# A change to a kernel

A Trainium2 kernel in raw Bass. Each change is traced through the code before it is run; then its result is given, and at the end why.

## The inputs

From the reference program:

~~~python
kernel_name = 'mk_xattn_ffn_d1_seqx_r4_f5fc03'
~~~

The reference program's inputs, by name, type and shape:

~~~text
x: float32 [8, 256, 512]
ctx_2048: float32 [8, 256, 512]
L0_xattn_Wi: float32 [1536, 16]
L0_xattn_bi: float32 [16]
L0_xattn_Wf: float32 [1536, 16]
L0_xattn_bf: float32 [16]
L0_xattn_ln_scale: float32 [512]
L0_ffn_gate_up_packed: int32 [2816, 64]
L0_ffn_gate_up_scales: float16 [4, 2816]
L0_ffn_down_packed: int32 [512, 176]
L0_ffn_down_scales: float16 [11, 512]
~~~

## The kernel

This version passes the check below. Parts that the changes do not touch are left out, as marked.

~~~python
from contextlib import ExitStack
import concourse.bass as bass
from concourse import mybir
F32 = mybir.dt.float32
F16 = mybir.dt.float16
I32 = mybir.dt.int32
ALU = mybir.AluOpType
ACT = mybir.ActivationFunctionType
AX = mybir.AxisListType
P = 128
B, S, E, NH = 8, 256, 512, 16
DH = E // NH
PAIRS = B // 2
TT = 2 * S // P
KT = E // P
HG = P // DH
# ... lines 17 to 24 stand in the diff
EPS_LN = 1e-5
EPS = 1e-6
FP4_SCALE = 16384.0
SIGN_MASK = 0x80008000 - (1 << 32)
MAGN_MASK = 0x0E000E00
VAR_MAX = 1e38
RSQRT_START = float(0x5F3759DF)
GROWS = DH + NH
GSIDE = 64
TDEEP = 4
SCORES_AT = tuple(2 * u + 1 for u in range(UNITS))
SCORES = {h: u for u, h in enumerate(SCORES_AT)}
EXPS = {h - 2: u for u, h in enumerate(SCORES_AT) if u}
MASKS = EXPS
VALUES = {h + 1: u for u, h in enumerate(SCORES_AT)}
READ_O = {h + 2: u for u, h in enumerate(SCORES_AT)}
# ... lines 41 to 49 stand in the diff
    def start(self, p):
        if self.per is None and self.n:
# ... lines 52 to 57 left out
    def wait(self):
        self.eng.wait_ge(self.sem, self.base + self.n)
# ... lines 60 to 66 stand in the diff
    out_pairs = out.rearrange("(p b) (c q) d -> p q (b c) d", b=2, q=P)
    negm_dram = nc.dram_tensor("negm_dram", (2 * NH, S), F32, kind="Internal").ap()
    es = ExitStack()
    with es:
        def sb(name, shape, dt=F32):
            return es.enter_context(nc.sbuf_tensor(name, shape, dt))
# ... lines 73 to 79 stand in the diff
        w_gate = sb("w_gate", [P, 3 * KT, GROWS])
# ... lines 81 to 89 stand in the diff
        tok = sb("tok", [P, TT, NH, DH + 1])
        xT = sb("xT", [P, 2 * KT, TT * P])
        v_sb = sb("v_sb", [P, TT, NH, DH + 1])
# ... lines 93 to 98 left out
        decay = sb("decay", [P, 2, NH])
        yT = sb("yT", [P, 2, KT, TT * P], F16)
        ffn = sb("ffn", [P, 8, TT * P])
        th = sb("th", [P, 2, TT * P])
        hT = sb("hT", [P, FT, TT * P])
        ts = sb("ts", [P, TDEEP, 2, TT * P])
        gates = negm[0:NH, 0].rearrange("q h s -> q (h s)").rearrange("q (g s) -> q g s", g=2)
        am = negm[0:NH, 1].rearrange("q h s -> q (h s)").rearrange("q (g s) -> q g s", g=2)
        lf = negm[0:NH, 2:4].rearrange("q u h s -> q (u h s)").rearrange("q (g s) -> q g s", g=4)
        nm = sb("nm", [NH, TT * P])
        aT = sb("aT", [P, 2, 2 * NH])
        floor = sb("floor", [P, 2, 2, NH])
# ... lines 111 to 115 left out
        vmean = sb("vmean", [P, 2, TT * NH])
        hn = sb("hn", [P, 4, TT * NH])
        hr = sb("hr", [P, TT * NH])
# ... lines 119 to 138 stand in the diff
            "p (g d) -> p g d", d=DH)
        pf = es.enter_context(nc.psum_tensor("pf", [P, 4, 512], F32))
        pq = es.enter_context(nc.psum_tensor("pq", [P, 3, 512], F32))
# ... lines 142 to 147 left out
        def bank(q, h, g):
            if spare(q, h):
                return pq[:, g] if g < 3 else po[:]
            return pf[:, g]
# ... lines 152 to 158 stand in the diff
        s_ctxT = sem("s_ctxT")
        s_res = sem("s_res")
        s_nm = sem("s_nm")
        s_negm = [sem(f"s_negm{i}") for i in range(4)]
# ... lines 163 to 176 stand in the diff
        dve_g2 = sem("dve_g2")
        dve_p = sem("dve_p")
# ... lines 179 to 184 left out
        xT_done = sem("xT_done")
# ... lines 186 to 230 left out
        def take_wait(eng):
            eng.sem_inc(waits_taken, 1)
        block = es.enter_context(nc.Block())
        @block.sync
        def _(sp):
            def load_ctx(p):
                if not (isinstance(p, int) and p == 0):
                    sp.wait_ge(st_done, UNITS * p)
                    take_wait(sp)
                    sp.wait_ge(v_ready, TT * p)
                sp.dma_start(ctx_sb[:], ctx_pairs[p]).then_inc(s_ctx, 16)
            def load_ctxT(p):
                if not (isinstance(p, int) and p == 0):
                    sp.wait_ge(qk_done, UNITS * p)
                for k in range(KT):
                    sp.dma_start(xT[:, KT + k].rearrange("q (b s) -> q b s", b=2), ctxT_pairs[p][:, k]
                                 ).then_inc(s_ctxT, 16)
# ... lines 248 to 255 stand in the diff
            def keep_residual(q):
                sp.wait_ge(yn_ready, q + 1)
                take_wait(sp)
                sp.wait_ge(x1_ready, 4 * q + 4)
                take_wait(sp)
                sp.dma_start(x_res[:], x_sb[:]).then_inc(s_res, 16)
                sp.wait_ge(s_res, 16 * q + 16)
                take_wait(sp)
            def spread_negm(p):
                sp.wait_ge(nm_ready, p + 1)
                take_wait(sp)
                if not (isinstance(p, int) and p == 0):
                    sp.wait_ge(exp_done, 2 * UNITS * p)
                sp.dma_start(negm_dram.rearrange("(b h) s -> h b s", b=2),
                             nm[:].rearrange("h (b s) -> h b s", b=2)).then_inc(s_nm, 16)
                sp.wait_ge(s_nm, 16 * p + 16)
                take_wait(sp)
                load_units(range(1))
                sp.wait_ge(back_done, p + 1)
                take_wait(sp)
                load_units(range(1, 4))
            def late_negm(p):
                for u in range(4, UNITS):
                    sp.wait_ge(exp_done, 2 * UNITS * p + 2 * u - 6)
# ... lines 280 to 287 left out
            def store(q, tiles):
                for tt in tiles:
                    sp.wait_ge(o_ready, TT * q + tt + 1)
                    sp.dma_start(out_pairs[q][:, tt], x_res[:, tt]).then_inc(s_out, 16)
                if tt == TT - 1:
                    sp.wait_ge(s_out, 16 * TT * q + 16 * TT)
                    take_wait(sp)
            def iteration(p, q, n):
                if q is not None:
                    keep_residual(q)
                if p is not None:
# ... lines 299 to 302 left out
                    if n is not None:
                        load_ctx(n)
                        load_ctxT(n)
                if n is not None and q is not None:
                    load_xg(n, q)
                if n is not None:
                    spread_negm(n)
# ... lines 310 to 331 stand in the diff
            iteration(None, PAIRS - 1, None)
        @block.gpsimd
        def _(pool):
            def setup():
                pool.memset(ident[:], 0.0).then_inc(const_ready, 1)
                pool.wait_ge(const_ready, 1)
# ... lines 338 to 357 stand in the diff
            def centre_v(p):
                if p > 0:
# ... lines 360 to 365 left out
                for tt in range(TT):
                    m = vmean[:, 1, tt * NH:(tt + 1) * NH].unsqueeze(2).to_broadcast([P, NH, DH])
# ... lines 368 to 370 left out
            def mask(p, u):
                for half in range(2):
                    pool.wait_ge(exp_done, 2 * UNITS * p + 2 * u + 1 + half)
                    take_wait(pool)
                    d = dmat[:, u % 2, half].rearrange("q k h s -> q (k h) s")
# ... lines 376 to 381 left out
                for half in range(2):
                    pool.wait_ge(mask_done, 2 * UNITS * p + 2 * u + 1 + half)
                    pool.tensor_tensor(vw[:, u % 2, 2 * half:2 * half + 2],
                                       v_sb[:, 2 * b, hg * HG + 2 * half:hg * HG + 2 * half + 2, :],
                                       dmat[:, u % 2, half, 0, :, P - 1:P].to_broadcast([P, 2, DH + 1]), ALU.mult
# ... lines 387 to 393 stand in the diff
                    pool.tensor_tensor(o, o, ln_row[:].rearrange("q (h d) -> q h d", d=DH), ALU.mult
                                       ).then_inc(ols_ready, 1)
            def residual1(p):
                pool.wait_ge(s_x, 16 * p + 16)
                for tt in range(TT):
                    pool.wait_ge(oscaled, TT * p + tt + 1)
                    xt = x_sb[:, tt].rearrange("q (h d) -> q h d", d=DH)
# ... lines 401 to 404 left out
            def sum_t(q, h):
                pool.wait_ge(t_ready, 4 * FT * q + 2 * h + 2)
                pool.wait_ge(acc_ready, 4 * FT * q + 2 * h + 2)
                acc = ffn[:, 4 + 2 * (h % 2) + h // 2 % 2]
                pool.tensor_tensor(acc, acc, ts[:, h % TDEEP, 1], ALU.add).then_inc(tsum_ready, 1)
# ... lines 410 to 414 left out
            def down_scale(q, tt):
                pool.wait_ge(ss_ready, TT * q + tt + 1)
                c = slice(tt, tt + 1)
                pool.tensor_scalar(ms[:, c], ssq[:, c], 1.0 / E, EPS, ALU.mult, ALU.add).then_inc(ms_ready, 1)
                pool.wait_ge(ms_ready, TT * q + tt + 1)
                pool.tensor_tensor(yr[:, c], ms[:, c], neghalf[:, c], ALU.pow).then_inc(yr_ready, 1)
            def residual2(q, tt):
                pool.wait_ge(y_scaled, TT * q + tt + 1)
                pool.wait_ge(s_res, 16 * q + 16)
                pool.tensor_tensor(x_res[:, tt], x_res[:, tt], th[:, 1], ALU.add).then_inc(o_ready, 1)
# ... lines 425 to 473 left out
        def _(act):
            chain = Chain(act, act_g)
            def read_xT(p):
                for m in range(KT):
                    act.wait_ge(xT_done, KT * p + m + 1)
# ... lines 479 to 481 left out
                    act.activation(xT[:, m], pq[:, m % 2], ACT.Copy).then_inc(xT_read, 1)
# ... lines 483 to 496 left out
            def exps(p, u, half):
# ... lines 498 to 505 left out
                for hh in range(HG // 2):
                    h = 2 * half + hh
                    bh = b * NH + hg * HG + h
                    for c in range(BLKS):
                        last = act.activation(dmat[:, u % 2, half, c, hh], negm[:, u % 4, h, c * P:(c + 1) * P],
                                              ACT.Exp, bias=aT[:, c, bh:bh + 1])
                last.then_inc(exp_done, 1)
            def read_o(p, u):
                hg, b = u // 2, u % 2
                act.wait_ge(pv_done, UNITS * p + u + 1)
                act.activation(tok[:, 2 * b:2 * b + 2, hg * HG:(hg + 1) * HG, :].rearrange(
                                   "q c h d -> q c (h d)"),
                               po[:, 0:2 * HG * (DH + 1)].rearrange("q (c n) -> q c n", c=2),
                               ACT.Copy).then_inc(o_read, 1)
# ... lines 520 to 525 left out
            def read_yT(p):
                for n in range(KT):
# ... lines 528 to 530 left out
                    act.activation(yT[:, 0, n], bank_y(p, n), ACT.Copy).then_inc(yh_ready, 1)
            def scale_t(q, h):
# ... lines 533 to 535 left out
                for g in range(2):
                    act.wait_ge(pu_done, 8 * FT * q + 4 * h + g + 1)
                    act.activation(ts[:, h % TDEEP, g], bank(q, h, g), ACT.Copy,
                                   scale=gu_scale[:, g * GU + o:g * GU + o + 1]).then_inc(t_ready, 1)
            def tanh(q, j):
# ... lines 541 to 543 left out
                elif j == 1 and q:
                    act.wait_ge(o_ready, TT * q)
                act.activation(th[:, j % 2], ffn[:, 4 + j % 2], ACT.Tanh, scale=0.5).then_inc(th_ready, 1)
            def down_squares(q, tt):
# ... lines 548 to 552 left out
                act.activation(th[:, 0], pf[:, tt], ACT.Square, accum_out=ssq[:, tt:tt + 1]
                               ).then_inc(ss_ready, 1)
            def down_scaled(q, tt):
                act.wait_ge(yr_ready, TT * q + tt + 1)
                if tt > 0:
# ... lines 558 to 588 stand in the diff
                        read_o(p, READ_O[h])
                    if q is not None:
# ... lines 591 to 625 left out
                if q is not None:
                    down_squares(q, 3)
# ... lines 628 to 634 stand in the diff
            iteration(0, None, 1)
            for p in range(1, PAIRS - 1):
# ... lines 637 to 640 left out
        def _(pe):
            def turn_x(p):
# ... lines 643 to 649 left out
                for m in range(KT):
                    if m >= 2:
                        pe.wait_ge(xT_read, KT * p + m - 1)
                    for tt in range(TT):
                        last = pe.transpose(pq[:, m % 2, tt * P:(tt + 1) * P], xg[:, tt, m * P:(m + 1) * P],
                                            ident[:])
                    last.then_inc(xT_done, 1)
            def gate_sums(p):
# ... lines 658 to 663 left out
                for k in range(KT):
                    for side in range(2):
                        r = side * GSIDE
                        last = pe.matmul(pm[r:r + GROWS, :], w_gate[:, side * KT + k], xT[:, side * KT + k],
                                         start=(k == 0), stop=(k == KT - 1))
                last.then_inc(g_done, 1)
            def turn_back(p):
# ... lines 671 to 674 left out
                for w in range(2):
                    for c in range(2):
                        for b in range(2):
                            k = (2 * (2 * w + c) + b) * NH
                            last = pe.transpose(pm[:, k:k + NH], am[:, w, b * S + c * P:b * S + (c + 1) * P],
                                                ident[0:NH, 0:NH])
                for b in range(2):
                    last = pe.transpose(pm[:, (8 + b) * NH:(9 + b) * NH], lf[:, 0, b * S + P:(b + 1) * S],
                                        ident[0:NH, 0:NH])
                last.then_inc(back_done, 1)
            def scores(p, q, u, hh):
# ... lines 686 to 697 left out
                for blk in range(BLKS):
                    t0 = b * S + blk * P
                    for half in range(2):
                        r = slice((2 * half + hh) * DH, (2 * half + hh + 1) * DH)
                        c = (blk * 2 + hh) * P
                        last = pe.matmul(pq[:, 2 * half, c:c + P], xT[r, KT + hg, t0:t0 + P],
                                         xT[r, hg, t0:t0 + P], start=True, stop=True)
                last.then_inc(qk_done if hh else qk_half, 1)
# ... lines 706 to 715 left out
            def values(p, q, u):
# ... lines 717 to 725 left out
                for half in range(2):
                    pe.wait_ge(prod_done, 2 * UNITS * p + 2 * u + 1 + half)
# ... lines 728 to 737 left out
            def turn_y(p):
# ... lines 739 to 748 left out
                for n in range(KT):
                    for tt in range(TT):
                        last = pe.transpose(bank_y(p, n)[:, tt * P:(tt + 1) * P],
                                            yn[:, tt, n * P:(n + 1) * P], ident[:])
                    last.then_inc(yT_done, 1)
            def ffn_up(q, h):
# ... lines 755 to 767 left out
                for g in range(KT):
# ... lines 769 to 777 left out
                    for part in range(2):
                        last = pe.matmul(bank(q, h, g), gu_val[:, h // 2 + h % 2 * FT, g], yT[:, part, g],
                                         start=(part == 0), stop=(part == 1))
                    last.then_inc(pu_done, 1)
            def down(q, tt, js):
# ... lines 783 to 786 left out
                for j in js:
                    if tt == 0:
                        pe.wait_ge(h_ready, FT * q + j + 1)
                    last = pe.matmul(pf[:, tt], hT[:, j, tt * P:(tt + 1) * P], w_down[:, j],
# ... lines 791 to 835 stand in the diff
                        if h in VALUES:
# ... lines 837 to 844 left out
                if q is not None:
                    down(q, 0, range(FT))
                    down(q, 1, range(FT))
# ... lines 848 to 850 left out
                if q is not None:
                    down(q, 2, range(FT))
                if p is not None:
                    turn_y(p)
                if q is not None:
                    down(q, 3, range(FT - 3))
                if n is not None:
# ... lines 858 to 870 stand in the diff
            iteration(None, PAIRS - 1, None)
        @block.vector
        def _(dve):
# ... lines 874 to 888 left out
            def norm1(p):
                dve.wait_ge(rstd1_ready, p + 1)
                for tt in range(TT):
                    last = dve.tensor_scalar(xg[:, tt], xg[:, tt], mv[:, 0, tt, 0:1], rs[:, 0, tt:tt + 1],
                                             ALU.subtract, ALU.mult)
                last.then_inc(xn_ready, 1)
            def v_means(p):
# ... lines 896 to 898 left out
                dve.tensor_scalar(vmean[:, 1], vmean[:, 0], -1.0 / DH, None, ALU.mult).then_inc(vmean_ready, 1)
            def gate_rows(p):
# ... lines 901 to 907 stand in the diff
                g2.link(dve.tensor_tensor(gates[:, 1], pm[f2, :], gates[:, 1], ALU.add))
                dve.scalar_tensor_tensor(lf[:, 0], gates[:, 1], -1.0, gates[:, 1], ALU.mult, ALU.max
                                         ).then_inc(absf_ready, 1)
                g2.link(dve.tensor_scalar(gates[:, 0], pm[0:NH, :], bias_col[0:NH], None, ALU.add))
                g2.link(dve.tensor_tensor(gates[:, 0], pm[GSIDE:GSIDE + NH, :], gates[:, 0], ALU.add))
            def scans(p):
                dve.wait_ge(softp_ready, p + 1)
                g2.link(dve.scalar_tensor_tensor(lf[:, 3], gates[:, 1], 0.0, lf[:, 2], ALU.min, ALU.subtract))
                batches = slice(0, S), slice(S, 2 * S)
# ... lines 917 to 919 left out
                ins = dve.tensor_tensor(am[:, 0], gates[:, 0], lf[:, 1], ALU.subtract)
# ... lines 921 to 928 left out
                dve.tensor_scalar(nm[:], lf[:, 2], -1.0, None, ALU.mult).then_inc(nm_ready, 1)
# ... lines 930 to 937 left out
            def read_a(p):
                dve.wait_ge(back_done, p + 1)
                dve.tensor_copy(aT[:].rearrange("q c n -> q (c n)"), pm[:, 0:4 * NH]).then_inc(aT_ready, 1)
# ... lines 941 to 949 left out
            def keep_state(p, u):
                dve.wait_ge(st_done, UNITS * p + u + 1)
                dve.tensor_tensor(state[:, u % 2], pq[:, 1, 0:HG * (DH + 1)].rearrange(
                    "q (h d) -> q h d", h=HG), own_rows[:], ALU.mult).then_inc(state_ready, 1)
            def later_part(p, u):
# ... lines 955 to 958 left out
                dve.tensor_tensor(later[:, u % 2], pq[:, 1, HG * (DH + 1):2 * HG * (DH + 1)].rearrange(
                                      "q (h d) -> q h d", h=HG),
                                  decay[:, b, hg * HG:(hg + 1) * HG].unsqueeze(2).to_broadcast(
                                      [P, HG, DH + 1]), ALU.mult).then_inc(later_ready, 1)
# ... lines 963 to 972 left out
            def head_scale(p):
# ... lines 974 to 990 left out
                for _ in range(3):
                    link(dve.tensor_tensor(hn[:, 0], hr[:], hr[:], ALU.mult))
                    link(dve.scalar_tensor_tensor(hn[:, 1], hn[:, 0], -0.5, hn[:, 3], ALU.mult, ALU.mult))
                    link(dve.scalar_tensor_tensor(hr[:], hn[:, 1], 1.5, hr[:], ALU.add, ALU.mult))
                for tt in range(TT):
                    dve.wait_ge(ols_ready, TT * p + tt + 1)
                    o = tok[:, tt, :, 0:DH]
                    r = hr[:, tt * NH:(tt + 1) * NH].unsqueeze(2).to_broadcast([P, NH, DH])
                    dve.tensor_tensor(o, o, r, ALU.mult).then_inc(oscaled, 1)
            def norm2_sums(p):
                for tt in range(TT):
                    dve.wait_ge(x1_ready, TT * p + tt + 1)
                    stats(po_steps, x_sb[:, tt], 1, tt)
                po_steps.wait()
                dve.tensor_scalar(vv[:, 1], mv[:, 1, :, 1], EPS_LN, None, ALU.add).then_inc(var2_ready, 1)
            def norm2(p):
# ... lines 1007 to 1014 stand in the diff
                for n in range(KT):
# ... lines 1016 to 1018 left out
            def ffn_up(q, h, p, u):
                j, w = h // 2, h % 2
                o = j + w * FT
                acc = ffn[:, 4 + 2 * w + j % 2]
# ... lines 1023 to 1028 left out
                dve.scalar_tensor_tensor(acc, bank(q, h, 2), gu_scale[:, 2 * GU + o:2 * GU + o + 1],
                                         ts[:, h % TDEEP, 0], ALU.mult, ALU.add).then_inc(acc_ready, 1)
                dve.wait_ge(pu_done, 8 * FT * q + 4 * h + 4)
                dve.wait_ge(acc_ready, 4 * FT * q + 2 * h + 1)
                dve.scalar_tensor_tensor(acc, bank(q, h, 3), gu_scale[:, 3 * GU + o:3 * GU + o + 1],
                                         acc, ALU.mult, ALU.add).then_inc(acc_ready, 1)
# ... lines 1035 to 1037 left out
            def gate(q, j):
                dve.wait_ge(th_ready, FT * q + j + 1)
                dve.scalar_tensor_tensor(th[:, j % 2], th[:, j % 2], 1.0, ffn[:, 4 + j % 2],
                                         ALU.add, ALU.mult).then_inc(gg_ready, 1)
            def last_down(q, tt):
                dve.wait_ge(yr_ready, TT * q + tt + 1)
                dve.wait_ge(s_res, 16 * q + 16)
                dve.scalar_tensor_tensor(x_res[:, tt], pf[:, tt], yr[:, tt:tt + 1], x_res[:, tt],
                                         ALU.mult, ALU.add).then_inc(o_ready, 1)
            own = [0]
            def step(ins):
# ... lines 1049 to 1095 stand in the diff
                    if u is not None and q is None:
                        products(p, u, range(BLKS))
                        keep_state(p, u)
                    if q is not None:
# ... lines 1100 to 1107 stand in the diff
                        add_later(p, ADD[h])
                    if q is None and 11 <= h < 11 + TT:
# ... lines 1110 to 1112 left out
                if q is None:
# ... lines 1114 to 1117 left out
                    gate_rows(n)
# ... lines 1119 to 1134 left out
                if n is not None:
                    gate_rows(n)
# ... lines 1137 to 1143 left out
                if n is not None:
                    read_a(n)
# ... lines 1146 to 1167 stand in the diff
    from concourse import mybir as _mybir
# ... lines 1169 to 1175 stand in the diff
        args.append(nc.dram_tensor(f"in_{name}", a.shape, _mybir.dt.from_np(a.dtype), kind="ExternalInput").ap())
    args.append(nc.dram_tensor("out_0", (B, S, E), F32, kind="ExternalOutput").ap())
    xattn_ffn(nc, *args)
    r = _run(nc, [arrays], core_ids=[0])
    return r.results[0]["out_0"]
~~~

## The check

Each version is built for the chip and then run in the instruction-level simulator with its race detector on. The run must end, and the outputs must be finite and agree with the reference within bounds. A version can fail by a data race, a semaphore race, a deadlock, NaN or inf, wrong values, a read of memory that it has not written, or a refusal by the build. The simulator fills memory that was never written with NaN and refuses most reads of bytes that still belong to an earlier tile.

## Change 1, to the kernel above

~~~diff
--- before.py
+++ after.py
@@ -17,8 +17,12 @@
 I = 1408
 FT = I // P
 GU = 2 * FT
-NW = E // 8
-DW = I // 8
+HALF = P // 2
+GROW = GU * KT
+MW = HALF // 2
+QROW = GROW // 4
+CHUNK = QROW * MW
+OW = E // 4
 BLKS = 2
 UNITS = 2 * KT
 PX = 1024.0
@@ -41,9 +45,13 @@
 ADD = {h + 2: u for u, h in enumerate(SCORES_AT)}
 SQUARES = {SCORES_AT[-2] + 3: 0, SCORES_AT[-1] + 3: 1}
 SPARE = 19
-GU_PREP = {0: range(5), 1: range(5, 7), 2: range(7, 9), 3: range(9, FT)}
-DN_PREP = {6: range(4), 7: range(4, 8), 8: range(8, FT)}
-DN_WORDS_AT = 2
+UP_CHUNKS = 8
+UP_FIRST = 4
+DOWN_CHUNKS = 4
+DOWN_PARTS = (range(4), range(4, 8), range(8, FT))
+WORDS_AT = {1 + i: i for i in range(UP_CHUNKS - UP_FIRST + DOWN_CHUNKS)}
+PARTS_AT = {9: 0, 10: 1, 11: 2}
+CONVERT_AT = {2 * i + 2: i for i in range(8)}
 class Chain:
     def __init__(self, eng, sem):
         self.eng, self.sem, self.per, self.n, self.base = eng, sem, None, 0, 0
@@ -60,7 +68,7 @@
     def link(self, ins):
         self.inc(ins)
         self.wait()
-def xattn_ffn(nc, x, ctx, ctxT, Wi, bi, Wf, bf, ln_scale, gu_packed, gu_scales, dn_packed, dn_scales, out):
+def xattn_ffn(nc, x, ctx, ctxT, w_gates, b_gates, ln_scale, gu_bytes, gu_scales, dn_bytes, dn_scales, out):
     x_pairs = x.rearrange("(p b) (c q) d -> p q (b c) d", b=2, q=P)
     ctx_pairs = ctx.rearrange("(p b) (c q) d -> p q (b c) d", b=2, q=P)
     ctxT_pairs = ctxT.rearrange("(p b) (k q) s -> p q k b s", b=2, q=P)
@@ -73,7 +81,7 @@
         def sem(name):
             return es.enter_context(nc.semaphore(name))
         ident = sb("ident", [P, P])
-        ident16 = sb("ident16", [P, P], F16)
+        shifts = sb("shifts", [P, 2], I32)
         neghalf = sb("neghalf", [P, TT])
         bias_col = sb("bias_col", [GROWS, 1])
         ln_row = sb("ln_row", [P, E])
@@ -81,9 +89,7 @@
         gu_val = sb("gu_val", [P, GU, KT, P], F16)
         w_down = sb("w_down", [P, FT, E])
         gu_scale = sb("gu_scale", [P, KT * GU])
-        dn_scale = sb("dn_scale", [P, FT * KT])
-        sc_raw = sb("sc_raw", [KT * GU, P], F16)
-        dsc_raw = sb("dsc_raw", [FT * KT, P], F16)
+        sc_raw = sb("sc_raw", [P, KT * GU], F16)
         x_sb = sb("x_sb", [P, TT, E])
         x_res = sb("x_res", [P, TT, E])
         ctx_sb = sb("ctx_sb", [P, TT, E])
@@ -119,20 +125,20 @@
         ssq = sb("ssq", [P, TT])
         ms = sb("ms", [P, TT])
         yr = sb("yr", [P, TT])
-        gu_words = x_res[:].rearrange("p a b -> p (a b)").bitcast(I32)[:, 0:GU * NW].rearrange(
-            "p (o w) -> p o w", o=GU)
-        dn_words = th[:].rearrange("p a b -> p (a b)").bitcast(I32)[:, 0:KT * DW].rearrange(
-            "p (o w) -> p o w", o=KT)
+        gu_words = ts[:].rearrange("p a b c -> p (a b c)").bitcast(I32)[:, 0:GROW * MW].rearrange(
+            "p (o w) -> p o w", w=MW)
+        dn_words = x_res[:].rearrange("p a b -> p (a b)").bitcast(I32)[:, 0:FT * OW].rearrange(
+            "p (o w) -> p o w", w=MW)
         bits = yT[:].rearrange("p a b c -> p (a b c)").bitcast(I32)
         gu_bits = hT[:].rearrange("p a b -> p (a b)").bitcast(I32).rearrange(
-            "p (o w i) -> p o w i", o=GU, i=4)
-        gu_fp4 = hT[:].rearrange("p a b -> p (a b)").bitcast(F16).rearrange(
-            "p (o k) -> p o k", o=GU)
-        dn_bits = ffn[:].rearrange("p a b -> p (a b)").bitcast(I32)[:, 0:KT * 4 * DW].rearrange(
-            "p (o w i) -> p o w i", o=KT, i=4)
-        dn_fp4 = ffn[:].rearrange("p a b -> p (a b)").bitcast(F16)[:, 0:KT * I].rearrange(
-            "p (o g w i h) -> p o i g w h", o=KT, g=FT, i=4, h=2)
-        dn_f32 = hT[:].rearrange("p a b -> p (a b)").rearrange("p (o k) -> p o k", o=KT)
+            "p (o i w) -> p o i w", i=2, w=MW)
+        gu_fp4 = hT[:].rearrange("p a b -> p (a b)").bitcast(F16).rearrange("p (o k) -> p o k", k=P)
+        dn_bits = ts[:].rearrange("p a b c -> p (a b c)").bitcast(I32)[:, 0:2 * FT * OW].rearrange(
+            "p (o i w) -> p o i w", i=2, w=MW)
+        dn_fp4 = ts[:].rearrange("p a b c -> p (a b c)").bitcast(F16)[:, 0:FT * E].rearrange(
+            "p (j e) -> p j e", e=E)
+        dn_scale = [ffn[:, 4:8].rearrange("p a b -> p (a b)").bitcast(F16).rearrange("p (j e) -> p j e", e=E),
+                    th[:].rearrange("p a b -> p (a b)").bitcast(F16).rearrange("p (j e) -> p j e", e=E)]
         xg = ffn[:, 0:TT]
         yn = tok[:].rearrange("p a b c -> p a (b c)")[:, :, 0:E]
         osq = dmat[:].rearrange("p a r b c d -> p (a r b c d)")[:, 0:TT * E].rearrange(
@@ -152,7 +158,11 @@
         def bank_y(p, n):
             return po[:] if n == 2 else pq[:, min(n, 2)]
         s_const = sem("s_const")
-        s_words = sem("s_words")
+        s_ln = sem("s_ln")
+        s_scales = sem("s_scales")
+        s_up = sem("s_up")
+        s_down = sem("s_down")
+        s_dsc = sem("s_dsc")
         s_x = sem("s_x")
         s_xg = sem("s_xg")
         s_ctx = sem("s_ctx")
@@ -163,14 +173,11 @@
         s_out = sem("s_out")
         const_ready = sem("const_ready")
         wg_ready = sem("wg_ready")
-        sc_done = sem("sc_done")
         sc_ready = sem("sc_ready")
         fp4_ready = sem("fp4_ready")
-        gut_done = sem("gut_done")
-        gut_read = sem("gut_read")
-        dn32_ready = sem("dn32_ready")
-        dnt_done = sem("dnt_done")
-        dnt_read = sem("dnt_read")
+        dn4_ready = sem("dn4_ready")
+        gu_ready = sem("gu_ready")
+        wd_ready = sem("wd_ready")
         waits_taken = sem("waits_taken")
         dve_w = sem("dve_w")
         dve_g1 = sem("dve_g1")
@@ -248,8 +255,6 @@
             def load_xg(p, q):
                 if p > 0:
                     sp.wait_ge(xT_done, KT * p)
-                if q is None and p > 0:
-                    sp.wait_ge(dn32_ready, 4 * KT)
                 sp.dma_start(xg, x_pairs[p]).then_inc(s_xg, 16)
             def load_x(p):
                 sp.dma_start(x_sb[:], x_pairs[p]).then_inc(s_x, 16)
@@ -310,22 +315,23 @@
                 if q is not None:
                     store(q, range(TT))
             load_xg(0, None)
+            sp.dma_start(w_gate[:], w_gates).then_inc(s_const, 16)
+            sp.dma_start(bias_col[:], b_gates).then_inc(s_const, 16)
+            load_ctxT(0)
+            for half in range(2):
+                sp.dma_start(gu_words[half * HALF:(half + 1) * HALF].rearrange("p o w -> p (o w)"), gu_bytes
+                             ).then_inc(s_up, 16)
+            sp.dma_start(sc_raw[:], gu_scales).then_inc(s_scales, 16)
             load_ctx(0)
-            load_ctxT(0)
-            for i, w in enumerate((Wi, Wf)):
-                sp.dma_start(w_gate[:, :, i * DH:i * DH + NH], w.rearrange("(k q) h -> q k h", q=P)
-                             ).then_inc(s_const, 16)
-            for i, v in enumerate((bi, bf)):
-                sp.dma_start(bias_col[i * DH:i * DH + NH], v.rearrange("(h o) -> h o", o=1)
-                             ).then_inc(s_const, 16)
-            sp.dma_start(ln_row[:], ln_scale.partition_broadcast(P)).then_inc(s_const, 16)
-            sp.dma_start(sc_raw[:], gu_scales.rearrange("g (o q) -> (g o) q", q=P)).then_inc(s_const, 16)
-            sp.dma_start(dsc_raw[:], dn_scales.rearrange("g (o q) -> (g o) q", q=P)).then_inc(s_const, 16)
-            sp.dma_start(gu_words, gu_packed.rearrange("(o q) w -> q o w", q=P)).then_inc(s_words, 16)
-            sp.dma_start(dn_words, dn_packed.rearrange("(o q) w -> q o w", q=P)).then_inc(s_words, 16)
+            for half in range(2):
+                sp.dma_start(dn_words[half * HALF:(half + 1) * HALF].rearrange("p o w -> p (o w)"), dn_bytes
+                             ).then_inc(s_down, 16)
+            sp.dma_start(dn_scale[0], dn_scales[0:8].partition_broadcast(P)).then_inc(s_dsc, 16)
+            sp.dma_start(dn_scale[1][:, 0:FT - 8], dn_scales[8:FT].partition_broadcast(P)).then_inc(s_dsc, 16)
+            sp.dma_start(ln_row[:], ln_scale.partition_broadcast(P)).then_inc(s_ln, 16)
             spread_negm(0)
             iteration(0, None, 1)
-            sp.wait_ge(fp4_ready, 3)
+            sp.wait_ge(dn4_ready, DOWN_CHUNKS)
             for p in range(1, PAIRS - 1):
                 iteration(p, p - 1, p + 1)
             iteration(PAIRS - 1, PAIRS - 2, None)
@@ -338,20 +344,18 @@
                 pool.affine_select(out=ident[:], in_=ident[:], compare_op=ALU.not_equal, fill=1.0, base=0,
                                    pattern=[[-1, P]], channel_multiplier=1).then_inc(const_ready, 1)
                 pool.wait_ge(const_ready, 2)
-                pool.tensor_copy(ident16[:], ident[:]).then_inc(const_ready, 1)
                 pool.memset(neghalf[:], -0.5).then_inc(const_ready, 1)
                 pool.memset(v_sb[:, :, :, DH:DH + 1], 1.0).then_inc(const_ready, 1)
-                pool.memset(w_gate[:, :, NH:DH], 0.0).then_inc(const_ready, 1)
                 pool.memset(own_rows[:], float(DH) ** -0.5).then_inc(const_ready, 1)
-                pool.wait_ge(const_ready, 7)
+                pool.wait_ge(const_ready, 5)
                 pool.affine_select(out=own_rows[:], in_=own_rows[:], compare_op=ALU.is_ge, fill=0.0, base=0,
                                    pattern=[[-DH, HG], [0, DH + 1]], channel_multiplier=1
                                    ).then_inc(const_ready, 1)
-                pool.wait_ge(const_ready, 8)
+                pool.wait_ge(const_ready, 6)
                 pool.affine_select(out=own_rows[:], in_=own_rows[:], compare_op=ALU.is_ge, fill=0.0,
                                    base=DH - 1, pattern=[[DH, HG], [0, DH + 1]], channel_multiplier=-1
                                    ).then_inc(const_ready, 1)
-                pool.wait_ge(const_ready, 9)
+                pool.wait_ge(const_ready, 7)
             def rstd1(p):
                 pool.wait_ge(var1_ready, p + 1)
                 pool.tensor_tensor(rs[:, 0], vv[:, 0], neghalf[:, 0:TT], ALU.pow).then_inc(rstd1_ready, 1)
@@ -387,7 +391,7 @@
                                        ).then_inc(vw_ready, 1)
             def by_ln_scale(p):
                 if isinstance(p, int) and p == 0:
-                    pool.wait_ge(s_const, 16 * 7)
+                    pool.wait_ge(s_ln, 16)
                 for tt in range(TT):
                     pool.wait_ge(osq_ready, 2 * p + 1 + tt // 2)
                     o = tok[:, tt, :, 0:DH]
@@ -558,31 +562,22 @@
                     act.wait_ge(o_ready, TT * q + tt)
                 act.activation(th[:, 1], pf[:, tt], ACT.Copy, scale=yr[:, tt:tt + 1]).then_inc(y_scaled, 1)
             def read_scales():
-                act.wait_ge(sc_done, 1)
-                act.activation(gu_scale[:].rearrange("q (g w o) -> q g w o", g=KT, w=2)[:, :, 0],
-                               pf[:, 0].bitcast(F16)[:, 0:KT * GU].rearrange(
-                                   "q (g w o) -> q g w o", g=KT, w=2)[:, :, 0],
-                               ACT.Copy, scale=1.0 / PX).then_inc(sc_ready, 1)
-                act.activation(gu_scale[:].rearrange("q (g w o) -> q g w o", g=KT, w=2)[:, :, 1],
-                               pf[:, 0].bitcast(F16)[:, 0:KT * GU].rearrange(
-                                   "q (g w o) -> q g w o", g=KT, w=2)[:, :, 1],
-                               ACT.Copy, scale=0.5 / PX).then_inc(sc_ready, 1)
-                act.activation(dn_scale[:], pf[:, 1].bitcast(F16)[:, 0:FT * KT], ACT.Copy,
-                               scale=FP4_SCALE).then_inc(sc_ready, 1)
-            def prepare(j):
-                for n in GU_PREP.get(j, ()):
-                    act.wait_ge(gut_done, n + 1)
-                    act.activation(gu_val[:, 2 * n:2 * n + 2].rearrange("q o g k -> q (o g k)"),
-                                   pf[:, n % 4].bitcast(F16), ACT.Copy, scale=FP4_SCALE).then_inc(gut_read, 1)
-                for n in DN_PREP.get(j, ()):
-                    act.wait_ge(dnt_done, n + 1)
-                    act.activation(w_down[:, n], pf[:, n % 4], ACT.Copy).then_inc(dnt_read, 1)
+                act.wait_ge(s_scales, 16)
+                raw = sc_raw[:].rearrange("q (g w o) -> q g w o", g=KT, w=2)
+                scale = gu_scale[:].rearrange("q (g w o) -> q g w o", g=KT, w=2)
+                for w, by in enumerate((1.0 / PX, 0.5 / PX)):
+                    act.activation(scale[:, :, w], raw[:, :, w], ACT.Copy, scale=by).then_inc(sc_ready, 1)
+            def convert(i):
+                act.wait_ge(fp4_ready, i // 2 + 1)
+                r = slice(i * QROW // 2, (i + 1) * QROW // 2)
+                act.activation(gu_val[:].rearrange("q o g k -> q (o g) k")[:, r], gu_fp4[:, r], ACT.Copy,
+                               scale=FP4_SCALE).then_inc(gu_ready, 1)
             def iteration(p, q, n):
                 for h in range(GU):
                     if q is not None:
                         scale_t(q, h)
-                    elif h % 2 == 0 and h > 0:
-                        prepare(h // 2)
+                    elif h in CONVERT_AT:
+                        convert(CONVERT_AT[h])
                     if h == 0 and q:
                         down_scaled(q - 1, TT - 1)
                     if p is not None and h in READ_O:
@@ -628,7 +623,6 @@
             read_xT(0)
             read_scales()
             softplus(0)
-            prepare(0)
             floors(0)
             exps(0, 0, 0)
             exps(0, 0, 1)
@@ -791,45 +785,10 @@
                                      start=(j == 0), stop=(j == FT - 1))
                 if js[-1] == FT - 1:
                     last.then_inc(dn_done, 1)
-            def prepare(j):
-                if j == 0:
-                    pe.wait_ge(const_ready, 6)
-                    pe.wait_ge(s_const, 16 * 7)
-                    pe.transpose(pf[:, 0].bitcast(F16)[:, 0:KT * GU], sc_raw[:], ident16[0:KT * GU, 0:KT * GU])
-                    pe.transpose(pf[:, 1].bitcast(F16)[:, 0:FT * KT], dsc_raw[:],
-                                 ident16[0:FT * KT, 0:FT * KT]).then_inc(sc_done, 1)
-                for n in GU_PREP.get(j, ()):
-                    if n == 0:
-                        pe.wait_ge(sc_ready, 3)
-                    pe.wait_ge(fp4_ready, 1 if 2 * n + 1 < FT else 2)
-                    if n >= 4:
-                        pe.wait_ge(gut_read, n - 3)
-                    for o in range(2):
-                        for g in range(KT):
-                            k = (o * KT + g) * P
-                            last = pe.transpose(
-                                pf[:, n % 4].bitcast(F16)[:, k:k + P],
-                                gu_fp4[:, 2 * n + o, g * P:(g + 1) * P],
-                                ident16[:])
-                    last.then_inc(gut_done, 1)
-                for n in DN_PREP.get(j, ()):
-                    if n == 0:
-                        pe.wait_ge(dn32_ready, 4 * KT)
-                        pe.wait_ge(gut_read, FT)
-                    if n >= 4:
-                        pe.wait_ge(dnt_read, n - 3)
-                    for o in range(KT):
-                        last = pe.transpose(
-                            pf[:, n % 4, o * P:(o + 1) * P],
-                            dn_f32[:, o, n * P:(n + 1) * P],
-                            ident[:])
-                    last.then_inc(dnt_done, 1)
             def iteration(p, q, n):
                 for h in range(GU):
                     if q is not None:
                         ffn_up(q, h)
-                    elif h % 2 == 0 and h > 0:
-                        prepare(h // 2)
                     if p is not None:
                         if q is None and h in VALUES and VALUES[h] + 1 < UNITS:
                             scores(p, q, VALUES[h] + 1, 0)
@@ -858,13 +817,13 @@
                     turn_back(n)
                 if q is not None:
                     down(q, 3, range(FT - 3, FT))
-            pe.wait_ge(const_ready, 6)
+            pe.wait_ge(const_ready, 2)
             turn_x(0)
             gate_sums(0)
-            prepare(0)
             turn_back(0)
             iteration(0, None, 1)
-            pe.wait_ge(dnt_read, FT)
+            pe.wait_ge(gu_ready, 8)
+            pe.wait_ge(wd_ready, FT)
             for p in range(1, PAIRS - 1):
                 iteration(p, p - 1, p + 1)
             iteration(PAIRS - 1, PAIRS - 2, None)
@@ -901,7 +860,7 @@
                 g2.start(p)
                 dve.wait_ge(g_done, p + 1)
                 if isinstance(p, int) and p == 0:
-                    dve.wait_ge(s_const, 16 * 7)
+                    dve.wait_ge(s_const, 16 * 2)
                 f = slice(DH, DH + NH)
                 f2 = slice(GSIDE + DH, GSIDE + DH + NH)
                 g2.link(dve.tensor_scalar(gates[:, 1], pm[f, :], bias_col[f], None, ALU.add))
@@ -1007,8 +966,8 @@
                 dve.wait_ge(rstd2_ready, p + 1)
                 po_steps.link(dve.tensor_scalar(rk[:], rs[:, 1], PX, None, ALU.mult))
                 for tt in range(TT):
-                    last = dve.tensor_scalar(yn[:, tt].rearrange("q (w i h) -> q w h i", i=4, h=2),
-                                             x_sb[:, tt].rearrange("q (w h i) -> q w h i", i=4, h=2),
+                    last = dve.tensor_scalar(yn[:, tt].rearrange("q (g b r) -> q g r b", g=KT, b=2),
+                                             x_sb[:, tt].rearrange("q (g r b) -> q g r b", g=KT, b=2),
                                              mv[:, 1, tt, 0:1], rk[:, tt:tt + 1], ALU.subtract, ALU.mult)
                 last.then_inc(yn_ready, 1)
             def low_yT(p):
@@ -1049,47 +1008,35 @@
                 ins.then_inc(dve_w, 1)
                 own[0] += 1
                 dve.wait_ge(dve_w, own[0])
-            def decode(words, dst, a, bb, i):
-                step(dve.tensor_scalar(a, words, 12 - 4 * i, SIGN_MASK, ALU.logical_shift_left,
-                                       ALU.bitwise_and))
-                if i < 3:
-                    step(dve.tensor_scalar(bb, words, 9 - 4 * i, MAGN_MASK, ALU.logical_shift_left,
-                                           ALU.bitwise_and))
-                else:
-                    step(dve.tensor_scalar(bb, words, 3, MAGN_MASK, ALU.logical_shift_right,
-                                           ALU.bitwise_and))
-                step(dve.tensor_tensor(dst(i), a, bb, ALU.bitwise_or))
-                if i == 3:
-                    dve.sem_inc(fp4_ready, 1)
+            def decode(words, dst, side):
+                a, b = (bits[:, k * CHUNK:(k + 1) * CHUNK].rearrange("q (o w) -> q o w", w=MW) for k in range(2))
+                step(dve.tensor_scalar(a, words, shifts[:, side:side + 1], None, ALU.logical_shift_left))
+                step(dve.tensor_scalar(b, a, 3, MAGN_MASK, ALU.logical_shift_right, ALU.bitwise_and))
+                step(dve.scalar_tensor_tensor(dst, a, SIGN_MASK, b, ALU.bitwise_and, ALU.bitwise_or))
             def gate_weights():
-                dve.wait_ge(s_const, 16 * 7)
-                dve.wait_ge(const_ready, 9)
+                dve.wait_ge(s_const, 16 * 2)
                 dve.tensor_tensor(w_gate[:, KT:2 * KT], w_gate[:, KT:2 * KT], w_gate[:, 2 * KT:3 * KT],
                                   ALU.add).then_inc(wg_ready, 1)
-            def prepare_up(j):
-                dve.wait_ge(s_words, 32)
-                o = slice(j * FT, (j + 1) * FT)
-                a, bb = (bits[:, k * FT * NW:(k + 1) * FT * NW].rearrange("q (o w) -> q o w", o=FT)
-                         for k in range(2))
-                for i in range(4):
-                    decode(gu_words[:, o], lambda i: gu_bits[:, o, :, i], a, bb, i)
-            def prepare_down(j):
-                if j < 4:
-                    dve.wait_ge(xT_done, KT)
-                    a, bb = (bits[:, k * KT * DW:(k + 1) * KT * DW].rearrange("q (o w) -> q o w", o=KT)
-                             for k in range(2))
-                    decode(dn_words, lambda i: dn_bits[:, :, :, i], a, bb, j)
-                    return
-                if j == 4:
-                    dve.wait_ge(gut_done, FT)
-                    dve.wait_ge(sc_ready, 3)
-                o = j - 4
-                for i in range(4):
-                    s = dn_scale[:].rearrange("q (g o) -> q g o", o=KT)[:, :, o]
-                    dve.tensor_tensor(
-                        dn_f32[:, o].rearrange("q (g w h i) -> q i g w h", g=FT, h=2, i=4)[:, i],
-                        dn_fp4[:, o, i], s.unsqueeze(2).unsqueeze(3).to_broadcast([P, FT, 16, 2]),
-                        ALU.mult).then_inc(dn32_ready, 1)
+            def decode_up(i):
+                if i == 0:
+                    dve.wait_ge(const_ready, 7)
+                    dve.wait_ge(s_up, 32)
+                r = slice(i // 2 * QROW, (i // 2 + 1) * QROW)
+                decode(gu_words[:, r], gu_bits[:, r, i % 2], i % 2)
+                if i % 2 == 1:
+                    dve.sem_inc(fp4_ready, 1)
+            def decode_down(i):
+                if i == 0:
+                    dve.wait_ge(s_down, 32)
+                r = slice(i // 2 * QROW, (i // 2 + 1) * QROW)
+                decode(dn_words[:, r], dn_bits[:, r, i % 2], i % 2)
+                dve.sem_inc(dn4_ready, 1)
+            def down_weights(part):
+                if part == 0:
+                    dve.wait_ge(s_dsc, 32)
+                for j in DOWN_PARTS[part]:
+                    dve.scalar_tensor_tensor(w_down[:, j], dn_fp4[:, j], FP4_SCALE, dn_scale[j // 8][:, j % 8],
+                                             ALU.mult, ALU.mult).then_inc(wd_ready, 1)
             def iteration(p, q, n):
                 for h in range(GU):
                     u = SCORES.get(h) if p is not None else None
@@ -1100,8 +1047,11 @@
                         ffn_up(q, h, p, u)
                         if h % 2 == 1 and h > 1:
                             gate(q, h // 2 - 1)
-                    elif DN_WORDS_AT <= h < DN_WORDS_AT + 8:
-                        prepare_down(h - DN_WORDS_AT)
+                    elif h in WORDS_AT:
+                        i = UP_FIRST + WORDS_AT[h]
+                        decode_up(i) if i < UP_CHUNKS else decode_down(i - UP_CHUNKS)
+                    elif h in PARTS_AT:
+                        down_weights(PARTS_AT[h])
                     if p is not None and h in VALUES:
                         later_part(p, VALUES[h])
                     if p is not None and h in ADD:
@@ -1146,22 +1096,27 @@
                 if p is None:
                     for tt in range(TT):
                         last_down(q, tt)
+            for half in range(2):
+                for side in range(2):
+                    step(dve.memset(shifts[half * HALF:(half + 1) * HALF, side:side + 1], 12 - 4 * half - 8 * side))
             norm1_sums(0)
             norm1(0)
+            gate_weights()
+            decode_up(0)
+            gate_rows(0)
             v_means(0)
-            gate_weights()
-            prepare_up(0)
-            gate_rows(0)
             scans(0)
             read_a(0)
-            prepare_up(1)
+            for i in range(1, UP_FIRST):
+                decode_up(i)
             iteration(0, None, 1)
+            dve.wait_ge(sc_ready, 2)
             for p in range(1, PAIRS - 1):
                 iteration(p, p - 1, p + 1)
             iteration(PAIRS - 1, PAIRS - 2, None)
             iteration(None, PAIRS - 1, None)
-_INS = ["x", "ctx_2048", "ctx_T", "L0_xattn_Wi", "L0_xattn_bi", "L0_xattn_Wf", "L0_xattn_bf", "L0_xattn_ln_scale",
-        "L0_ffn_gate_up_packed", "L0_ffn_gate_up_scales", "L0_ffn_down_packed", "L0_ffn_down_scales"]
+_INS = ["x", "ctx_2048", "ctx_T", "gate_weights", "gate_biases", "L0_xattn_ln_scale",
+        "gate_up_bytes", "gate_up_scales", "down_bytes", "L0_ffn_down_scales"]
 def kernel(**inputs):
     import numpy as _np
     import concourse.bacc as _bacc
@@ -1169,7 +1124,19 @@
     from concourse.bass_utils import run_bass_kernel_spmd as _run
     nc = _bacc.Bacc("TRN2", target_bir_lowering=False, num_devices=1)
     arrays, args = {}, []
-    inputs = dict(inputs, ctx_T=_np.asarray(inputs["ctx_2048"]).transpose(0, 2, 1))
+    gates = _np.zeros((P, 3 * KT, GROWS), _np.float32)
+    biases = _np.zeros((GROWS, 1), _np.float32)
+    for i, (w, b) in enumerate((("L0_xattn_Wi", "L0_xattn_bi"), ("L0_xattn_Wf", "L0_xattn_bf"))):
+        gates[:, :, i * DH:i * DH + NH] = _np.asarray(inputs[w]).reshape(3 * KT, P, NH).transpose(1, 0, 2)
+        biases[i * DH:i * DH + NH, 0] = _np.asarray(inputs[b])
+    up = _np.ascontiguousarray(inputs["L0_ffn_gate_up_packed"]).view(_np.uint8).reshape(GU, P, KT, HALF)
+    down = _np.ascontiguousarray(inputs["L0_ffn_down_packed"]).view(_np.uint8).reshape(KT, 2, MW, 2, FT, HALF)
+    scales = _np.asarray(inputs["L0_ffn_gate_up_scales"]).reshape(KT, GU, HALF, 2)
+    inputs = dict(
+        inputs, ctx_T=_np.asarray(inputs["ctx_2048"]).transpose(0, 2, 1), gate_weights=gates, gate_biases=biases,
+        gate_up_bytes=_np.ascontiguousarray(up.transpose(3, 0, 2, 1)).reshape(HALF, GU * KT * P).view(_np.int32),
+        gate_up_scales=scales.transpose(3, 2, 0, 1).reshape(P, KT * GU),
+        down_bytes=_np.ascontiguousarray(down.transpose(5, 4, 0, 2, 3, 1)).reshape(HALF, FT * E).view(_np.int32))
     for name in _INS:
         a = _np.ascontiguousarray(inputs[name])
         arrays[f"in_{name}"] = a
~~~

### Trace

1. Hunks in order.
- Constants: HALF=64, GROW=22·4=88, MW=32, QROW=22, CHUNK=704, OW=128. Schedules: WORDS_AT h=1..8, PARTS_AT h=9..11, CONVERT_AT h=2,4..16.
- Signature: host-prepared gate weights, biases, bytes and scales.
- Tiles: `ident16`, `dn_scale`, `dsc_raw` go; `shifts` [P,2] I32 comes; `sc_raw` becomes [P,88] F16.
- Views: `gu_words` and `dn_bits` on `ts`, `dn_words` on `x_res`, `gu_bits` on `hT`, down scales on `ffn[:,4:8]` and `th`.
- Semaphores: `s_ln, s_scales, s_up, s_down, s_dsc, dn4_ready, gu_ready, wd_ready`.
- SP: one wait leaves `load_xg`; DMAs are reordered; a `dn4_ready` wait comes before iteration 1.
- Pool: two constants go, and the counts shrink to 7.
- ACT: `read_scales` from SBUF, `convert(i)`. PE: `prepare` gone.
- DVE: new `decode`, permuted `yn`, new startup order. Host: repacking.

2. Sizes. `ts` has 4·2·512=4096 words; `gu_words` needs 88·32=2816, `dn_bits` 2·11·128=2816. `x_res` has 2048; `dn_words` needs 1408, so 44 rows of 32. `hT` has 5632 words = 88·2·32, and 11264 halves = 88·128. `yT` has 4096 halves = 2048 words; two chunks need 1408. `ffn[:,4:8]` gives 4096 halves = 8×512. `th` gives 2048 = 4×512, of which 3 rows are filled. All fit. SBUF use shrinks.

3. DMA shapes. `gu_bytes` is [64, 11264 bytes] = [64,2816] int32, written to partitions 0–63 and 64–127. `down_bytes` is [64, 5632 bytes] = [64,1408]. `dn_scales[0:8]` broadcast is [P,8,512], and `[8:FT]` goes to `[:,0:3]`. The old view `(g o)` with g=11, o=4, q=128 confirms an (11,512) array. Each semaphore is waited at its total: `s_up` 32, `s_down` 32, `s_dsc` 32, `s_const` 32, `s_scales` 16, `s_ln` 16. No partial count is trusted.

4. Are the nibbles right? Shifts are 12−4·half−8·side: half 0 gives 12 and 4, half 1 gives 8 and 0. With 12, bits 0–3 reach 12–15 and bits 16–19 reach 28–31: low nibbles of bytes 0 and 2. With 4: bytes 1 and 3. The upper half takes the high nibbles. `a >> 3 & 0x0E000E00` brings magnitude bits 12–14 to 9–11 and 28–30 to 25–27, and the sign is kept by 0x80008000. The encoding equals the old one.

5. Column order of up. Word w holds channels 4w..4w+3; side s, half-word h is channel 4w+s+2h, stored at 64s+2w+h. So position 64b+r is channel 2r+b. `scales.transpose(3,2,0,1)` puts column 2r+b on partition 64b+r: the same. Sample: w=1, side 1, h=0 is channel 5, at position 66; 2·2+1=5.

6. Contraction of up. Partition 64·half+byte holds element 2·byte+half of block g. `yn` is written as `(g b r)` from `x_sb` as `(g r b)`, so turned partition 64b+r carries 2r+b. They agree.

7. Down. e splits as (o, s, w, t), stored as bytes (o, w, t, s), byte 2t+s. Side i extracts bytes i and 2+i, so t=h, s=i, and the place is 64s+2w+t: natural e. Partition 64·half+byte is inner index 2·byte+half, matching the order of `hT` from step 5. The scale depends only on (j,e), so the permutation inside j is harmless. FP4_SCALE enters once, in `down_weights`.

8. Operand legality. The shift uses an int32 `[P,1]` pointer on int32 data. The Trainium skill's page on DVE scalar operands says that in bit-vector mode 4-byte pointer scalars arrive as raw bits and logical ops are exact on the 32-bit lane. Shift 0 is harmless. `scalar_tensor_tensor(dst, a, SIGN_MASK, b, ALU.bitwise_and, ALU.bitwise_or)` passes an integer immediate in a different instruction than before. That same page gives raw 32-bit immediates in this mode; the skill does not say how the builder encodes this one. A residual risk stays. All SBUF inputs start at partition 0.

9. Decode schedule on DVE. Chunks 0–3 run before iteration 0, 4–7 at h=1..4, down 0–3 at h=5..8, parts at h=9..11. Does `dn_bits` overwrite unread `gu_words`? The last up read is at h=4, and every instruction goes through `step`, which waits its own `dve_w` count. Down chunk 0 at h=5 follows those waits. `a` and `b` are likewise ordered. `shifts` is written under four `step` calls.

10. `fp4_ready` rises after odd chunks 1,3,5,7, to 1..4. `convert(0)` wants 1, rows 0–10; `convert(4)` at h=10 wants 3, rows 44–54; `convert(7)` at h=16 wants 4, rows 77–87. DVE delivers value 4 at h=4, so ACT does not wait on something DVE issues behind it. `sem_inc` follows a completion wait.

11. Reuse by real owners. PE waits `gu_ready` 8 and `wd_ready` 11 before iteration 1. ACT's write of `ts` in `scale_t` waits `pu_done`, thus follows the DVE reads of `dn_fp4`. `th` and `ffn[:,4:8]` are written after `pu_done` products too. `hT` is rewritten after ACT's converts for the same reason. `yT` is written by `read_yT(0)`, behind `yn_ready` from DVE norm2, after h=8. `x_res` is refilled behind `sp.wait_ge(dn4_ready, DOWN_CHUNKS)`.

12. The removed `load_xg` wait guarded `dn_bits` in `ffn`; `xg` is `ffn[:,0:TT]` and the new scale view begins at row 4, so they are disjoint. PE no longer waits `sc_ready`. ACT's reads of `gu_scale` follow `pu_done`, which follows `gu_ready`, posted by ACT behind `read_scales` on a strict FIFO queue. DVE waits `sc_ready` 2 itself.

13. Constants. Pool posts 1,2, then 3,4,5, then 6,7. PE's 2 covers `ident`. `own_rows` is read by DVE after `const_ready` 7 in `decode_up(0)`. The v_sb ones are followed by Pool's wait on 7 before any centring. The dropped memset of `w_gate[:, :, NH:DH]` is replaced by host zeros. `gates` reshape (12,128,16) transposed matches `(k q) h`; `bias_col` rows 32–47 receive bf. Other waits on these semaphores may stand in omitted lines; none printed exceeds 7 or 32.

14. Startup cycle? DVE: norm1, gate_weights, decode_up(0), gate_rows, v_means, scans. PE needs `xn_ready` and `wg_ready`, both earlier. ACT needs `s_scales` before softplus, and SP issues that load before waiting in `spread_negm(0)`. `v_means` now sits after `gate_rows`; its first lines are left out, but ctx is loaded unconditionally for p=0. No cycle shows.

15. Weighing. Layouts, counts and reuse all close. The riskiest new access is `dn_bits` over `gu_words` in `ts`, closed by `dve.wait_ge(dve_w, own[0])`, with later reuse closed by `pe.wait_ge(wd_ready, FT)`. What remains is the encoding of the new bitwise instruction. The forecast is a pass.

Verdict before the run: it passes the check (chance of passing: 80 in 100).

### Result

The version passed the check. It also gave the right result on a Trainium2 chip.

## Why change 1 passed

A near version failed with a data race:

~~~text
RaceCondition: Serialization hazard (Pool instruction with Q7 core 0 writing SBUF partitions 64-79 then Pool instruction with Q7 core 4 writing SBUF partitions 64-79): the earlier instruction is Pool instruction #11 and engine Pool is only synchronized with Pool instructions through #7 when the current instruction issues; two Q7 cores both reading, or both writing, the same 16 SBUF partitions at the same time can corrupt data and hang the Pool engine (seen on trn2 hardware). Make the Pool engine wait for the earlier instruction's completion before it issues the current one.
Earlier instruction:
[cut]
~~~

From that version to this one (the hunks that bear on the fault; one other is left out):

~~~diff
--- before.py
+++ after.py
@@ -345,20 +345,16 @@
                                    pattern=[[-1, P]], channel_multiplier=1).then_inc(const_ready, 1)
                 pool.wait_ge(const_ready, 2)
-                for half in range(2):
-                    for side in range(2):
-                        pool.memset(shifts[half * HALF:(half + 1) * HALF, side:side + 1],
-                                    12 - 4 * half - 8 * side).then_inc(const_ready, 1)
                 pool.memset(neghalf[:], -0.5).then_inc(const_ready, 1)
                 pool.memset(v_sb[:, :, :, DH:DH + 1], 1.0).then_inc(const_ready, 1)
                 pool.memset(own_rows[:], float(DH) ** -0.5).then_inc(const_ready, 1)
-                pool.wait_ge(const_ready, 9)
+                pool.wait_ge(const_ready, 5)
                 pool.affine_select(out=own_rows[:], in_=own_rows[:], compare_op=ALU.is_ge, fill=0.0, base=0,
                                    pattern=[[-DH, HG], [0, DH + 1]], channel_multiplier=1
                                    ).then_inc(const_ready, 1)
-                pool.wait_ge(const_ready, 10)
+                pool.wait_ge(const_ready, 6)
                 pool.affine_select(out=own_rows[:], in_=own_rows[:], compare_op=ALU.is_ge, fill=0.0,
                                    base=DH - 1, pattern=[[DH, HG], [0, DH + 1]], channel_multiplier=-1
                                    ).then_inc(const_ready, 1)
-                pool.wait_ge(const_ready, 11)
+                pool.wait_ge(const_ready, 7)
             def rstd1(p):
                 pool.wait_ge(var1_ready, p + 1)
@@ -1024,5 +1020,5 @@
             def decode_up(i):
                 if i == 0:
-                    dve.wait_ge(const_ready, 11)
+                    dve.wait_ge(const_ready, 7)
                     dve.wait_ge(s_up, 32)
                 r = slice(i // 2 * QROW, (i // 2 + 1) * QROW)
@@ -1101,4 +1097,7 @@
                     for tt in range(TT):
                         last_down(q, tt)
+            for half in range(2):
+                for side in range(2):
+                    step(dve.memset(shifts[half * HALF:(half + 1) * HALF, side:side + 1], 12 - 4 * half - 8 * side))
             norm1_sums(0)
             norm1(0)
~~~

The place most easily broken is the writing of `shifts`, whose second half starts at partition 64. Here the DVE writes it: `step(dve.memset(shifts[half * HALF:(half + 1) * HALF, side:side + 1], 12 - 4 * half - 8 * side))`. `step` waits on `dve_w` after each of the four, so `decode` reads finished values. The printed Pool constants that remain, `ident`, `neghalf`, `v_sb` and `own_rows`, all start at partition 0, so each Q7 core keeps the same 16 partitions from one to the next.

The near version had Pool write `shifts`. With a start of 64, core 0 serves 64-79; in the following `pool.memset(neghalf[:], -0.5)`, which starts at 0, core 4 serves them. No wait stood between: the next one was `pool.wait_ge(const_ready, 9)`, after three more memsets. The message's #11 is likely the last `shifts` memset and the later instruction likely the `neghalf` one; the printed part names no tile.

The two wrote different tiles, so this is no overlap of bytes. The deciding rule comes from the message: two cores both writing the same 16 partitions need a completion wait between the instructions. The GPSIMD skill page adds that consecutive Pool instructions are no barrier between cores. With four increments gone, `decode_up` waits for 7 where it waited for 11.

The trace in hindsight. The forecast was right. Steps 3 to 7 carry the values: 2816 and 1408 words, shifts 12, 4, 8, 0, and the position 66 for channel 5 all recount. Steps 9 to 12 carry the reuse of `ts`, `x_res`, `hT` and `yT`. Step 9 names the four `step` calls and step 13 counts Pool's increments as 1,2, then 3,4,5, then 6,7, but neither asks which Q7 cores serve an operand starting at partition 64, the point the near version fails on. The result settles step 8's doubt about how `SIGN_MASK` is encoded. Step 11's order of `yT` after h=8 and step 14's start of `v_means` rested partly on left-out lines.

To carry over. When small constants are filled by partition halves, check the start partitions of consecutive Pool instructions: if they differ, two Q7 cores can both write the same 16 partitions, and where they do, a completion wait, an explicit drain or another engine is needed even for different tiles.
